# A change to a kernel

A Trainium2 kernel in raw Bass. Each change is traced through the code before it is run; then its result is given, and at the end why.

## The inputs

From the reference program:

~~~python
kernel_name = 'mk_adaln_attn_ffn_d1_seqx_r4_553b1d'
~~~

The reference program's inputs, by name, type and shape:

~~~text
x: float32 [8, 512, 256]
cond_1024: float32 [8, 256]
L0_cond_Wx: float32 [256, 256]
L0_cond_Wh: float32 [256, 256]
L0_cond_b: float32 [256]
L0_attn_A_log: float32 [64]
L0_attn_D: float32 [256]
L0_attn_C_re: float32 [256, 64]
L0_attn_C_im: float32 [256, 64]
L0_attn_log_dt: float32 [256]
L0_cond2_W_f: float32 [256, 256]
L0_cond2_b_f: float32 [256]
L0_cond2_W_i: float32 [256, 256]
L0_cond2_b_i: float32 [256]
L0_cond2_W_h: float32 [256, 256]
L0_cond2_b_h: float32 [256]
L0_ffn_router_w: float32 [256, 16]
L0_ffn_router_b: float32 [16]
L0_ffn_w_gate: float32 [16, 256, 352]
L0_ffn_w_up: float32 [16, 256, 352]
L0_ffn_w_down: float32 [16, 352, 256]
L0_ffn_sw_gate: float32 [256, 352]
L0_ffn_sw_up: float32 [256, 352]
L0_ffn_sw_down: float32 [352, 256]
~~~

## The kernel

This version passes the check below. Parts that the changes do not touch are left out, as marked.

~~~python
from contextlib import ExitStack
import concourse.bass as bass
from concourse import mybir
F32 = mybir.dt.float32
I32 = mybir.dt.int32
BF16 = mybir.dt.bfloat16
ACT = mybir.ActivationFunctionType
ALU = mybir.AluOpType
AX = mybir.AxisListType
P = 128
B, S, D = 8, 512, 256
C = D // P
TB = S // P
R = B * TB
Q = 32
J = P // Q
W = D // J
FILL = 256
G = 8
NST = 64
NH = NST // Q
NG = D // J
CG = 4
NCH = NG // CG
F = 352
FT = [(0, 128), (128, 128), (256, 96)]
NE, K = 16, 2
CAP = int(-(-1.25 * B * S * K // NE))
CT = CAP // P
HALF = CAP // 2
N = B * S
PIECES = 8
EPS = 1e-8
WARM = 16
TURNS = [[(0, t, 6, t) for t in range(4)], [(1, t, 7, t) for t in range(4)], [(c, 4, 6, c) for c in range(2)]]
EARLY = 2
def build(nc, x_tok, x_steps, h0_rec, h0_gate, wx_d, wh_d, b_rec_d, a_bc_d, a_q_d, dt_bc_d, dt_q_d, c_q_d, d_k_d,
          gate_w, gate_b, router_w, router_b, sh_gate, sh_up, sh_down, ex_gate, ex_up, ex_down,
          ident_d, consts_d, iota_t_d, tri_d, resets_d, iota_e_d, out, stage):
    k_pad = nc.dram_tensor("k_pad", [D, 2 * P], F32).ap()
    slots_in = nc.dram_tensor("slots_in", [NE * CAP, D], F32).ap()
    slots_out = nc.dram_tensor("slots_out", [NE * CAP, D], F32).ap()
    with ExitStack() as ctx:
        def sb(name, shape, dt=F32):
            return ctx.enter_context(nc.sbuf_tensor(name, shape, dt))
        def sem(name):
            return ctx.enter_context(nc.semaphore(name))
        xtok = sb("xtok", [P, R, D])
        big = sb("big", [P, R * D])
        uT = big[:, :].rearrange("p (k t b) -> p k t b", k=C, b=B)
        hidT = big[:, :].rearrange("p (c r t) -> p c r t", c=C, t=P)
        tok = sb("tok", [P, R * D])
        u_tok = tok[:, :].rearrange("p (g j r) -> p g j r", j=J, r=R)
        hid_tok = tok[:, :].rearrange("p (r d) -> p r d", d=D)
        mid = sb("mid", [P, R * D])
        x1T = mid[:, :].rearrange("p (c r t) -> p c r t", c=C, t=P)
        arena = sb("arena", [P, 11776])
        wx = sb("wx", [P, C, D])
        wh = sb("wh", [P, C, D])
        brow = sb("brow", [1, D])
        h0r = sb("h0r", [P, C, B])
        h0g = sb("h0g", [P, C, B])
        a_bc = sb("a_bc", [P, NST])
        a_q = sb("a_q", [P, NH])
        dt_bc = sb("dt_bc", [P, NG, J])
        dt_q = sb("dt_q", [P, NG])
# ... lines 67 to 75 left out
        consts = sb("consts", [P, 8])
        iota_t = sb("iota_t", [P, P])
        tri = sb("tri", [P, 2, P])
        resets = sb("resets", [P, NE, R])
        iota_e = sb("iota_e", [P, 2, NE])
        zero = sb("zero", [P, CT * D])
        xst = sb("xst", [P, 2, C, G, B])
        zt = sb("zt", [P, 2, W])
        hring = sb("hring", [P, 2 * G, C, B])
        def part(at, shape):
            n = 1
            for s in shape:
                n *= s
            v = arena[:, at:at + n]
            if len(shape) == 2:
                return v.rearrange("p (a b) -> p a b", a=shape[0])
            if len(shape) == 3:
                return v.rearrange("p (a b c) -> p a b c", a=shape[0], b=shape[1])
            if len(shape) == 4:
                return v.rearrange("p (a b c d) -> p a b c d", a=shape[0], b=shape[1], c=shape[2])
            return v
# ... lines 97 to 109 left out
        wt = part(7808, [2, R])
        lgT = part(8000, [2, 512])
        swg = part(9100, [C, F])
        swu = part(9804, [C, F])
        swd = part(10508, [3, D])
        sact3 = mid[:, 6400:7936].rearrange("p (f t) -> p f t", f=3)
        sup = mid[:, 3840:4864].rearrange("p (z t) -> p z t", z=2)
        ssil = part(8000, [2, 512])
        xg = mid[:, 0:2560].rearrange("p (z t d) -> p z t d", z=2, t=CT)
        xgT = mid[:, 2560:3840].rearrange("p (c t) -> p c t", c=C)
        eact = mid[:, 3840:5760].rearrange("p (f t) -> p f t", f=3)
        esil = mid[:, 5760:6400].rearrange("p (z t) -> p z t", z=2)
        yo = arena[:, 0:2560].rearrange("p (z t d) -> p z t d", z=2, t=CT)
        ewg = arena[:, 2560:3968].rearrange("p (z c f) -> p z c f", z=2, c=C)
        ewu = arena[:, 3968:5376].rearrange("p (z c f) -> p z c f", z=2, c=C)
        ewd = arena[:, 5376:6912].rearrange("p (z f d) -> p z f d", z=2, f=3)
        NGB = 8
        gath = mid[:, 0:NGB * D].rearrange("p (z d) -> p z d", z=NGB)
        ps = ctx.enter_context(nc.psum_tensor("ps", [P, 8, 512], F32))
        names = """s_const s_x s_ps0 s_zero s_dtm s_dta s_lam s_kq s_kqe s_kc s_kmm s_kev s_sum s_zt s_h s_xdone s_hist
            s_utr s_uev s_ust s_pa s_pe s_qa s_qe s_tmm s_st s_xc s_qmm s_y s_ytr s_x1 s_c s_out
            s_x1tr s_x1ev s_gmm s_fic s_r s_ap s_ip s_new s_q s_w s_cs s_hid s_htr s_hev s_hadd s_lg s_lge s_ltr s_z s_e s_cnt s_rank s_idx
            s_sw s_smm s_ssil s_sact s_sdn s_sacc s_sc s_zf
            s_xtr s_xev s_emm s_esil s_eact s_edn s_eev s_comb""".split()
        sems = {n: sem(n) for n in names}
        (s_const, s_x, s_ps0, s_zero, s_dtm, s_dta, s_lam, s_kq, s_kqe, s_kc, s_kmm, s_kev, s_sum, s_zt, s_h, s_xdone, s_hist,
         s_utr, s_uev, s_ust, s_pa, s_pe, s_qa, s_qe, s_tmm, s_st, s_xc, s_qmm, s_y, s_ytr, s_x1, s_c, s_out,
         s_x1tr, s_x1ev, s_gmm, s_fic, s_r, s_ap, s_ip, s_new, s_q, s_w, s_cs, s_hid, s_htr, s_hev, s_hadd, s_lg, s_lge, s_ltr, s_z, s_e, s_cnt, s_rank, s_idx,
         s_sw, s_smm, s_ssil, s_sact, s_sdn, s_sacc, s_sc, s_zf,
         s_xtr, s_xev, s_emm, s_esil, s_eact, s_edn, s_eev, s_comb) = [sems[n] for n in names]
        s_xs = [sem("s_xs0"), sem("s_xs1")]
        s_kst = sem("s_kst")
        s_late = sem("s_late")
        s_t0 = [sem("s_t00"), sem("s_t01")]
        s_yst = [sem("s_yst0"), sem("s_yst1")]
        s_ew = [sem("s_ew0"), sem("s_ew1")]
        s_xg = [sem("s_xg0"), sem("s_xg1")]
        s_g = [sem(f"s_g{i}") for i in range(NGB)]
        block = ctx.enter_context(nc.Block())
# ... lines 149 to 152 left out
        LOADED, LATE = 16 * len(loads), 16 * len(late)
        @block.sync
        def _(sp):
            for z in range(2):
                sp.dma_start(xst[:, z], x_steps[z]).then_inc(s_xs[z], 16)
            for dst, src in loads:
                sp.dma_start(dst[:], src).then_inc(s_const, 16)
            sp.wait_ge(s_zero, 1)
            sp.dma_start(k_pad[:, 0:P].rearrange("(c p) t -> p c t", p=P), zero[:, 0:C * P].rearrange("p (c t) -> p c t", c=C)).then_inc(s_kst, 16)
            sp.wait_ge(s_kst, 16)
            kv = k_pad[:, P:2 * P].rearrange("(c q j) t -> j c q t", c=J, j=CG)
            def ahead(i, z):
                sp.wait_ge(s_xdone, 2 * i + z + 1)
                sp.dma_start(xst[:, z], x_steps[bass.ds(2 * i + 2 + z, 1)].rearrange("o p k t b -> (o p) k t b")).then_inc(s_xs[z], 16)
            with sp.Fori(0, NCH) as i:
                for z in range(2):
                    ahead(i, z)
                sp.wait_ge(s_kev, i + 1)
                for j in range(CG):
                    sp.dma_start(kv[j, :, bass.ds(i, 1)].rearrange("c q t -> (c q) t"), ksb[Q * j:Q * j + J]).then_inc(s_kst, 16)
            with sp.Fori(NCH, NCH + PIECES) as i:
                for z in range(2):
                    ahead(i, z)
                sp.dma_start(xtok[:, bass.ds(i * (R // PIECES) - NCH * (R // PIECES), R // PIECES)], x_tok[:, bass.ds(i * (R // PIECES) - NCH * (R // PIECES), R // PIECES)]).then_inc(s_x, 16)
            with sp.Fori(NCH + PIECES, S // G // 2 - 1) as i:
                for z in range(2):
# ... lines 179 to 183 left out
            def toeplitz(z, chunk):
                for g in range(CG):
                    sp.dma_start(tp[:, z, g, :, 0:P], kt[:, :, bass.ds(chunk * CG + g, 1), :].rearrange("p j o t -> p j (o t)")).then_inc(s_t0[z], 16)
            for z in range(2):
                toeplitz(z, z)
            for e in range(NE):
                sp.dma_start(slots_in[e * CAP:(e + 1) * CAP].rearrange("(p t) d -> p (t d)", p=P), zero[:]).then_inc(s_zf, 16)
            with sp.Fori(1, NCH // 2) as i:
                for z in range(2):
# ... lines 193 to 199 left out
            if stage == 2:
                sp.wait_ge(s_hid, 2 * B)
                sp.dma_start(out.rearrange("p r d -> p (r d)"), big[:]).then_inc(s_out, 16)
                sp.wait_ge(s_out, 16)
                return
            sp.wait_ge(s_x1, NCH)
            sp.dma_start(swg, sh_gate).then_inc(s_sw, 16)
            sp.dma_start(swu, sh_up).then_inc(s_sw, 16)
            sp.dma_start(swd, sh_down).then_inc(s_sw, 16)
            def weights(z, e):
                sp.dma_start(ewg[:, z], ex_gate[bass.ds(e, 1)].rearrange("o p c f -> (o p) c f")).then_inc(s_ew[z], 16)
                sp.dma_start(ewu[:, z], ex_up[bass.ds(e, 1)].rearrange("o p c f -> (o p) c f")).then_inc(s_ew[z], 16)
                sp.dma_start(ewd[:, z], ex_down[bass.ds(e, 1)].rearrange("o p c f -> (o p) c f")).then_inc(s_ew[z], 16)
            def inputs(z, e):
                sp.dma_start(xg[:, z], slots_in[bass.ds(e * CAP, CAP)].rearrange("(t p) d -> p t d", p=P)).then_inc(s_xg[z], 16)
            sp.wait_ge(s_idx, 1)
            for z in range(2):
                weights(z, z)
            sp.wait_ge(s_sc, 16 * R * K)
            for z in range(2):
                inputs(z, z)
            def results(z, e):
                sp.dma_start(slots_out[bass.ds(e * CAP, CAP)].rearrange("(t p) d -> p t d", p=P), yo[:, z]).then_inc(s_yst[z], 16)
            with sp.Fori(0, NE // 2 - 1) as i:
                for z in range(2):
                    sp.wait_ge(s_xtr, 6 * i + 3 * z + 3)
                    inputs(z, 2 * i + z + 2)
                    sp.wait_ge(s_edn, 10 * i + 5 * z + 5)
                    weights(z, 2 * i + z + 2)
                    sp.wait_ge(s_eev, 10 * i + 5 * z + 5)
                    results(z, 2 * i + z)
            for z in range(2):
                sp.wait_ge(s_eev, 5 * (NE - 2 + z) + 5)
                results(z, NE - 2 + z)
            for r in range(R):
                sp.wait_ge(s_comb, 2 * r + 2)
                sp.dma_start(out[:, r], xtok[:, r]).then_inc(s_out, 16)
            sp.wait_ge(s_out, 16 * R)
        @block.gpsimd
        def _(pool):
            pool.memset(zero[:], 0.0).then_inc(s_zero, 1)
            def decay_args(z, chunk, done):
                d = dta_q[:, bass.ds(CG * chunk, CG), :].rearrange("p g h -> p (g h)")
                pool.tensor_tensor(qx[:, z], d.unsqueeze(2).to_broadcast([P, CG * NH, P]), iota_t[:].unsqueeze(1).to_broadcast([P, CG * NH, P]), ALU.mult).then_inc(done, 1)
            def power_args(z, chunk):
                pool.tensor_tensor(tp[:, z, :, :, P:P + NST].rearrange("p g j n -> p (g j) n"), dt_bc[:, bass.ds(CG * chunk, CG), :].rearrange("p g j -> p (g j)").unsqueeze(2).to_broadcast([P, CG * J, NST]),
                                   a_bc[:].unsqueeze(1).to_broadcast([P, CG * J, NST]), ALU.mult).then_inc(s_pa, 1)
            pool.wait_ge(s_const, LOADED)
            pool.wait_ge(s_dta, 1)
            decay_args(0, 0, s_kq)
            with pool.Fori(1, NCH) as i:
                pool.wait_ge(s_zero, 1)
                pool.wait_ge(s_kmm, i)
                decay_args(0, i, s_kq)
# ... lines 254 to 259 left out
            def conv_args(s, z):
                pool.wait_ge(s_zero, 1)
                pool.wait_ge(s_tmm, s + 1)
                power_args(z, s + 2)
                pool.wait_ge(s_zero, 1)
                pool.wait_ge(s_qmm, 2 * s + 2)
                decay_args(z, s + 2, s_qa)
# ... lines 267 to 269 left out
            if stage == 1:
                return
            def gate_products(n, b, z, first):
                v = lambda m: gbuf[:, z, m]
                pool.wait_ge(s_zero, 1)
                pool.wait_ge(s_r, n + 1)
                pool.tensor_tensor(v(4), v(0), v(2), ALU.mult).then_inc(s_ap, 1)
                pool.tensor_tensor(v(5), v(1), v(2), ALU.mult).then_inc(s_ip, 1)
                if not first:
                    hidden_sum(n - 1, b - (1 - z), 1 - z)
                pool.wait_ge(s_zero, 1)
                pool.wait_ge(s_ip, n + 1)
                pool.wait_ge(s_fic, 3 * n + 3)
                pool.tensor_tensor(v(5), v(5), v(3), ALU.mult).then_inc(s_new, 1)
                pool.wait_ge(s_zero, 1)
                pool.wait_ge(s_q, n + 1)
                pool.wait_ge(s_new, n + 1)
                pool.tensor_tensor(v(5), v(5), v(7), ALU.mult).then_inc(s_w, 1)
            def hidden_sum(n, b, z):
                pool.wait_ge(s_zero, 1)
                pool.wait_ge(s_cs, n + 1)
                pool.tensor_tensor(hidT[:, z, bass.ds(TB * b, TB), :].rearrange("p r t -> p (r t)"), gbuf[:, z, 7], gbuf[:, z, 6], ALU.add).then_inc(s_hid, 1)
            for z in range(2):
                gate_products(z, 0, z, z == 0)
# ... lines 294 to 299 left out
            for n in range(2 * B):
                b, c = n // 2, n % 2
                pool.wait_ge(s_hev, n + 1)
                pool.tensor_tensor(xtok[:, 4 * b:4 * b + 4, c * P:(c + 1) * P], xtok[:, 4 * b:4 * b + 4, c * P:(c + 1) * P],
                                   hid_tok[:, 4 * b:4 * b + 4, c * P:(c + 1) * P], ALU.add).then_inc(s_hadd, 1)
            for b in range(EARLY):
                for f, (f0, fw) in enumerate(FT):
                    nf = 3 * b + f
                    pool.wait_ge(s_ssil, nf + 1)
                    if b >= 1:
                        pool.wait_ge(s_sdn, b)
                    pool.tensor_tensor(sact3[0:fw, f], ssil[0:fw, nf % 2], sup[0:fw, nf % 2], ALU.mult).then_inc(s_sact, 1)
            pool.wait_ge(s_zf, 16 * NE)
            pool.wait_ge(s_idx, 1)
            for r in range(R):
                for k in range(K):
                    pool.indirect_dma_start(out=slots_in[:, :], out_offset=bass.IndirectOffsetOnAxis(ap=idx[:, k, r:r + 1], axis=0),
                                            in_=hid_tok[:, r, :], in_offset=None, bounds_check=NE * CAP - 1, oob_is_err=False).then_inc(s_sc, 16)
            for z in range(2):
                pool.wait_ge(s_yst[z], 8 * NE)
            for n in range(K * R):
                r, k = n // 2, n % 2
                if n >= NGB:
                    pool.wait_ge(s_comb, n - NGB + 1)
                pool.indirect_dma_start(out=gath[:, n % NGB], out_offset=None, in_=slots_out[:, :],
                                        in_offset=bass.IndirectOffsetOnAxis(ap=idx[:, 2 + k, r:r + 1], axis=0)).then_inc(s_g[n % NGB], 16)
        @block.tensor
        def _(pe):
            pe.wait_ge(s_ps0, 1)
            pe.wait_ge(s_zero, 1)
            zero16 = zero[:].bitcast(BF16)
            def keep_up(columns):
                nc.tensor.matmul(ps[:, 6, 0:columns], zero16[:, 0:P], zero16[:, 0:columns], start=True, stop=True)
            def kernel_sums():
                for h in range(NH):
                    for j in range(CG):
                        last = nc.tensor.matmul(ps[Q * j:Q * j + J, 2, 0:P], cblk[:, j, h], qx[:, 0, NH * j + h], start=h == 0, stop=h == NH - 1, tile_position=(0, Q * j))
                last.then_inc(s_kmm, 1)
            def xpart(bank, t):
                for k in range(C):
                    for j in range(J):
                        nc.tensor.matmul(ps[Q * j:Q * j + B, bank, t * W:(t + 1) * W], xst[:, bank, k, t], wx[:, k, j * W:(j + 1) * W],
                                         start=t == 0 and k == 0, stop=False, skip_group_check=True, tile_position=(0, Q * j))
                for j in range(J):
                    last = nc.tensor.matmul(ps[Q * j:Q * j + B, bank, t * W:(t + 1) * W], tri[0:1, 1, 0:B], brow[:, j * W:(j + 1) * W],
                                            start=False, stop=False, skip_group_check=True, tile_position=(0, Q * j))
                return last
# ... lines 347 to 352 left out
            last.then_inc(s_xdone, 1)
            def steps(i, bank, more, kernel):
                for t in range(G):
                    n = bank * G + t
# ... lines 357 to 374 left out
            IT = S // G // 2
# ... lines 376 to 423 left out
            def by_time(s, z, wait):
                pe.wait_ge(s_y, 2 * s + 2)
                if wait:
                    pe.wait_ge(s_x1, s - 1)
                for g in range(CG):
                    last = nc.tensor.transpose(ps[:, 4 + z, g * P:(g + 1) * P], ysb[:, z, g], ident[:])
                last.then_inc(s_ytr, 1)
                for _ in range(2):
                    keep_up(512)
# ... lines 433 to 450 left out
            def x1_turned(b):
                for c in range(C):
                    if b >= 3:
                        pe.wait_ge(s_hev, 2 * (b - 3) + c + 1)
                    elif b >= 1:
                        pe.wait_ge(s_x1ev, 2 * (b - 1) + c + 1)
                    for tb in range(TB):
                        last = nc.tensor.transpose(ps[:, 6 + c, tb * P:(tb + 1) * P], xtok[:, 4 * b + tb, c * P:(c + 1) * P], ident[:])
                    last.then_inc(s_x1tr, 1)
            def hid_turned(b):
                pe.wait_ge(s_hid, 2 * b + 2)
                for c in range(C):
                    pe.wait_ge(s_x1ev, min(2 * (b + 2) + c + 1, 2 * B))
                    if b >= B - 2:
                        pe.wait_ge(s_hev, 2 * (b - 1) + c + 1)
                    for tb in range(TB):
                        last = nc.tensor.transpose(ps[:, 6 + c, tb * P:(tb + 1) * P], hidT[:, c, 4 * b + tb, :], ident[:])
                    last.then_inc(s_htr, 1)
# ... lines 469 to 500 left out
            for b in range(B):
                for f, (f0, fw) in enumerate(FT):
                    if nf >= 2:
                        pe.wait_ge(s_sact, nf - 1)
                    for h, w in enumerate((swg, swu)):
                        for c in range(C):
                            last = nc.tensor.matmul(ps[0:fw, 2 * h + nf % 2, :], w[:, c, f0:f0 + fw], hidT[:, c, 4 * b:4 * b + 4, :].rearrange("p r t -> p (r t)"), start=c == 0, stop=c == C - 1)
                    last.then_inc(s_smm, 1)
                    nf += 1
                pe.wait_ge(s_sact, nf)
# ... lines 511 to 516 left out
                if b == 0:
# ... lines 518 to 520 left out
                    last.then_inc(s_rank, 1)
            def inputs_turned(i, z, units):
                pe.wait_ge(s_xg[z], 16 * i + 16)
                for u in units:
                    if u == 2:
                        pe.wait_ge(s_xev, 6 * i + 3 * z + 1)
                    for c, t, bank, at in TURNS[u]:
                        last = nc.tensor.transpose(ps[:, bank, at * P:(at + 1) * P], xg[:, z, t, c * P:(c + 1) * P], ident[:])
                    last.then_inc(s_xtr, 1)
            def expert(i, z, first, more):
                pe.wait_ge(s_xev, 6 * i + 3 * z + 3)
                pe.wait_ge(s_ew[z], 48 * i + 48)
                for m in range(6):
                    hf, f = m // 3, m % 3
                    f0, fw = FT[f]
                    if not (first and m < 2):
                        pe.wait_ge(s_eact, 12 * i + 6 * z + m - 1)
                    for h, w in enumerate((ewg, ewu)):
                        for c in range(C):
                            last = nc.tensor.matmul(ps[0:fw, 2 * h + m % 2, 0:HALF], w[:, z, c, f0:f0 + fw], xgT[:, c, hf * HALF:(hf + 1) * HALF], start=c == 0, stop=c == C - 1)
                    last.then_inc(s_emm, 1)
                if more:
                    inputs_turned(i + z, 1 - z, (0, 1))
                for t in range(CT):
                    pe.wait_ge(s_eact, 12 * i + 6 * z + (3 if (t + 1) * P <= HALF else 6))
                    if not (first and t < 2):
                        pe.wait_ge(s_eev, 10 * i + 5 * z + t - 1)
                    for f, (f0, fw) in enumerate(FT):
                        last = nc.tensor.matmul(ps[:, 4 + (z + t) % 2, 0:D], eact[0:fw, f, t * P:(t + 1) * P], ewd[0:fw, z, f], start=f == 0, stop=f == 2)
                    last.then_inc(s_edn, 1)
                    if more and t == 0:
                        inputs_turned(i + z, 1 - z, (2,))
            inputs_turned(0, 0, (0, 1, 2))
            for z in range(2):
                expert(0, z, z == 0, True)
            with pe.Fori(1, NE // 2 - 1) as i:
                for z in range(2):
                    expert(i, z, False, True)
# ... lines 559 to 561 left out
        def _(act):
# ... lines 563 to 570 left out
            def steps(i, kernel):
                for n in range(2 * G):
                    act.wait_ge(s_zt, 2 * G * i + n + 1)
                    nc.scalar.activation(hring[:, n], zt[:, n % 2].rearrange("p (k q) -> p k q", k=C)[:, :, 0:B], ACT.Tanh).then_inc(s_h, 1)
                    if kernel and 2 <= n < 2 + CG * NH:
                        if n == 2:
                            act.wait_ge(s_kq, i + 1)
                        last = nc.scalar.activation(qx[:, 0, n - 2], qx[:, 0, n - 2], ACT.Exp, scale=-1.0)
                        if n == 1 + CG * NH:
                            last.then_inc(s_kqe, 1)
# ... lines 581 to 584 left out
            def powers(s, z):
                act.wait_ge(s_pa, s + 1)
                nc.scalar.activation(tp[:, z, :, :, P:P + NST], tp[:, z, :, :, P:P + NST], ACT.Exp, scale=consts[:, 4:5]).then_inc(s_pe, 1)
            def decays(s, z):
                act.wait_ge(s_qa, s + 1)
                nc.scalar.activation(qx[:, z], qx[:, z], ACT.Exp, scale=-1.0).then_inc(s_qe, 1)
            def sums_out(s, z, wait):
                if wait:
                    act.wait_ge(s_ytr, s - 1)
                for hb in range(2):
                    act.wait_ge(s_qmm, 2 * s + hb + 1)
                    nc.scalar.activation(ysb[:, z, 2 * hb:2 * hb + 2], ps[:, 2 * z + hb, 0:2 * (P + NST)].rearrange("p (g t) -> p g t", g=2)[:, :, 0:P], ACT.Copy).then_inc(s_y, 1)
# ... lines 597 to 613 left out
            def x1_out(b):
                for c in range(C):
                    act.wait_ge(s_zero, 1)
                    act.wait_ge(s_x1tr, 2 * b + c + 1)
                    nc.scalar.activation(x1T[:, c, bass.ds(TB * b, TB), :], ps[:, 6 + c, :].rearrange("p (r t) -> p r t", r=TB), ACT.Copy).then_inc(s_x1ev, 1)
            def gates(n, z, wait):
                act.wait_ge(s_gmm, n + 1)
                if wait:
                    act.wait_ge(s_new, n - 1)
                for q, function in enumerate((ACT.Sigmoid, ACT.Sigmoid, ACT.Identity)):
                    nc.scalar.activation(gbuf[:, z, q if q < 2 else 3], ps[:, 3 * z + q, :], function, bias=gb[:, q, z:z + 1]).then_inc(s_fic, 1)
            def hid_out(b):
                for c in range(C):
                    act.wait_ge(s_zero, 1)
                    act.wait_ge(s_htr, 2 * b + c + 1)
                    nc.scalar.activation(hid_tok[:, bass.ds(TB * b, TB), c * P:(c + 1) * P], ps[:, 6 + c, :].rearrange("p (r d) -> p r d", r=TB), ACT.Copy).then_inc(s_hev, 1)
            x1_out(0)
            x1_out(1)
# ... lines 632 to 645 left out
            act.wait_ge(s_hid, 2 * B)
            nc.scalar.activation(lgT, ps[:, 0:2, :], ACT.Copy).then_inc(s_lge, 1)
            act.wait_ge(s_z, 1)
            nc.scalar.activation(rt[:, 1], rt[:, 1], ACT.Exp).then_inc(s_e, 1)
            act.preload_act_table(ACT.Silu)
            for nf in range(3 * B):
                fw = FT[nf % 3][1]
                act.wait_ge(s_smm, nf + 1)
                if nf >= 2:
                    act.wait_ge(s_sact, nf - 1)
                silu = nc.scalar.activation(ssil[0:fw, nf % 2], ps[0:fw, nf % 2, :], ACT.Silu)
                if nf < 3 * EARLY:
                    silu = nc.scalar.activation(sup[0:fw, nf % 2], ps[0:fw, 2 + nf % 2, :], ACT.Copy)
                silu.then_inc(s_ssil, 1)
            def expert(i, z, first):
                for m in range(6):
                    fw = FT[m % 3][1]
                    act.wait_ge(s_emm, 12 * i + 6 * z + m + 1)
                    if not (first and m < 2):
                        act.wait_ge(s_eact, 12 * i + 6 * z + m - 1)
                    nc.scalar.activation(esil[0:fw, m % 2], ps[0:fw, m % 2, 0:HALF], ACT.Silu).then_inc(s_esil, 1)
                for t in range(CT):
                    act.wait_ge(s_edn, 10 * i + 5 * z + t + 1)
                    if t == 0 and not first_two(i, z, first):
                        act.wait_ge(s_yst[z], 16 * i)
                    nc.scalar.activation(yo[:, z, t], ps[:, 4 + (z + t) % 2, 0:D], ACT.Copy).then_inc(s_eev, 1)
            def first_two(i, z, first):
                return isinstance(i, int) and i == 0
            expert(0, 0, True)
            expert(0, 1, False)
            with act.Fori(1, NE // 2) as i:
                for z in range(2):
                    expert(i, z, False)
        @block.vector
        def _(dve):
            chain = [0]
            def link(ins):
                ins.then_inc(s_c, 1)
                chain[0] = chain[0] + 1
                dve.wait_ge(s_c, chain[0])
            nc.vector.memset(ps[:, 0:4], 0.0).then_inc(s_ps0, 1)
            dve.wait_ge(s_const, LOADED)
            nc.vector.memset(xc[:], 0.0)
            nc.vector.tensor_copy(hring[:, 2 * G - 1], h0r[:]).then_inc(s_h, 1)
            dve.wait_ge(s_dtm, 4)
            nc.vector.tensor_tensor(dta_q[:], dt_q[:].unsqueeze(2).to_broadcast([P, NG, NH]), a_q[:].unsqueeze(1).to_broadcast([P, NG, NH]), ALU.mult).then_inc(s_dta, 1)
            def kernel_states(i):
                c = c_q[:, bass.ds(CG * i, CG), :].rearrange("p g h -> p (g h)")
                nc.vector.tensor_tensor(cblk.rearrange("p g h j -> p (g h) j"), c.unsqueeze(2).to_broadcast([P, CG * NH, J]), consts[:, 0:J].unsqueeze(1).to_broadcast([P, CG * NH, J]), ALU.mult).then_inc(s_kc, 1)
            def kernel_out(i):
                dve.wait_ge(s_kmm, i + 1)
                dve.wait_ge(s_kst, 16 * CG * i + 16)
                nc.vector.tensor_scalar(ksb[:, 1:P], ps[:, 2, 1:P], 1.0, None, ALU.mult)
                nc.vector.tensor_tensor(ksb[:, 0:1], ps[:, 2, 0:1], d_k[:, bass.ds(i, 1)], ALU.add).then_inc(s_kev, 1)
            IT = S // G // 2
            def keep(i, half):
                dve.wait_ge(s_h, 2 * G * i + G * half + G + 1)
                nc.vector.tensor_scalar(uT[:, :, bass.ds(i * (-2 * G) + (S - G - G * half), G), :], hring[:, G * half:G * half + G][:, ::-1].rearrange("p t k b -> p k t b"), 1.0, None, ALU.mult).then_inc(s_hist, 1)
            def turn(i, n):
                dve.wait_ge(s_sum, 2 * G * i + n + 1)
                bank, t = n // G, n % G
                nc.vector.transpose(zt[:, n % 2], ps[:, bank, t * W:(t + 1) * W]).then_inc(s_zt, 1)
            def steps(i, kernel):
                for n in range(2 * G):
                    turn(i, n)
                    if n == G:
                        keep(i, 0)
                    if kernel and n == 4:
                        kernel_states(i)
                    if kernel and n == 13:
                        kernel_out(i)
                keep(i, 1)
# ... lines 718 to 731 left out
            def states(z, chunk):
                nc.vector.tensor_scalar(ust[:, z].rearrange("p g j r -> p (g j r)"), u_tok[:, bass.ds(CG * chunk, CG)].rearrange("p g j r -> p (g j r)"), 1.0, None, ALU.mult).then_inc(s_ust, 1)
# ... lines 734 to 746 left out
            def add_x(chunk, z):
                dve.wait_ge(s_ytr, chunk + 1)
                for j in range(J):
                    xv = xtok[:, :, bass.ds(NG * j + CG * chunk, CG)].rearrange("p r g -> p g r")
                    last = nc.vector.tensor_tensor(xv, ps[:, 4 + z, :].rearrange("p (g j r) -> p j g r", g=CG, j=J)[:, j], xv, ALU.add)
                last.then_inc(s_x1, 1)
            dve.wait_ge(s_uev, 16)
            dve.wait_ge(s_x, 16 * PIECES)
            PER = 5
# ... lines 756 to 777 left out
            def sums(n, z):
                dve.wait_ge(s_w, n + 1)
                nc.vector.tensor_tensor_scan(gbuf[:, z, 7], gbuf[:, z, 5], zeros, 0.0, ALU.add, ALU.add).then_inc(s_cs, 1)
            def gate(n, b, z, first):
                v = lambda m: gbuf[:, z, m]
                dve.wait_ge(s_fic, 3 * n + 2)
                link(nc.vector.scalar_tensor_tensor(v(2), v(0), EPS, v(1), ALU.add, ALU.add))
                nc.vector.reciprocal(v(2), v(2)).then_inc(s_r, 1)
                if not first:
                    sums(n - 1, 1 - z)
                dve.wait_ge(s_ap, n + 1)
                link(nc.vector.tensor_scalar(v(4), v(4), EPS, None, ALU.add))
                nc.vector.tensor_tensor_scan(v(7)[:, ::-1], v(4)[:, ::-1], zeros, 1.0, ALU.mult, ALU.add).then_inc(s_q, 1)
                nc.vector.tensor_tensor_scan(v(6), v(4), zeros, h0g[:, z, bass.ds(b, 1)], ALU.mult, ALU.add)
# ... lines 792 to 802 left out
            def shared_sum(b):
                dve.wait_ge(s_sdn, b + 1)
                dve.wait_ge(s_hadd, 2 * b + 2)
                for q in range(2):
                    last = nc.vector.tensor_tensor(xtok[:, 4 * b + 2 * q:4 * b + 2 * q + 2, :], ps[:, 4 + q, :].rearrange("p (r d) -> p r d", r=2), xtok[:, 4 * b + 2 * q:4 * b + 2 * q + 2, :], ALU.add)
                last.then_inc(s_sacc, 1)
# ... lines 809 to 818 left out
            link(nc.vector.tensor_reduce(row(0), v(0), AX.X, ALU.max))
            nc.vector.tensor_tensor(v(1), v(0), wide(0), ALU.subtract).then_inc(s_z, 1)
            dve.wait_ge(s_e, 1)
            link(nc.vector.tensor_reduce(row(1), v(1), AX.X, ALU.add))
# ... lines 823 to 856 left out
            last.then_inc(s_idx, 1)
            for b in range(1, B):
                if b >= EARLY:
                    for f, (f0, fw) in enumerate(FT):
                        nf = 3 * b + f
                        dve.wait_ge(s_ssil, nf + 1)
                        dve.wait_ge(s_sdn, b)
                        nc.vector.tensor_tensor(sact3[0:fw, f], ssil[0:fw, nf % 2], ps[0:fw, 2 + nf % 2, :], ALU.mult).then_inc(s_sact, 1)
                shared_sum(b)
            def inputs_out(i, z, first):
                for u, tiles in enumerate(TURNS):
                    dve.wait_ge(s_xtr, 6 * i + 3 * z + u + 1)
                    if u == 0 and not first:
                        dve.wait_ge(s_emm, 12 * i + 6 * z)
                    c, t, bank, at = tiles[0]
                    n = len(tiles)
                    if u < 2:
                        ins = nc.vector.tensor_copy(xgT[:, u, 0:n * P], ps[:, bank, 0:n * P])
                    else:
                        ins = nc.vector.tensor_copy(xgT[:, :, t * P:(t + 1) * P], ps[:, bank, at * P:(at + n) * P].rearrange("p (c t) -> p c t", c=C))
                    ins.then_inc(s_xev, 1)
            def expert(i, z, first, more):
                for m in range(6):
                    hf, f = m // 3, m % 3
                    fw = FT[f][1]
                    dve.wait_ge(s_esil, 12 * i + 6 * z + m + 1)
                    if m == 0 and not first:
                        dve.wait_ge(s_edn, 10 * i + 5 * z)
                    nc.vector.tensor_tensor(eact[0:fw, f, hf * HALF:(hf + 1) * HALF], esil[0:fw, m % 2], ps[0:fw, 2 + m % 2, 0:HALF], ALU.mult).then_inc(s_eact, 1)
                if more:
                    inputs_out(i + z, 1 - z, False)
            inputs_out(0, 0, True)
            for z in range(2):
                expert(0, z, z == 0, True)
            with dve.Fori(1, NE // 2 - 1) as i:
                for z in range(2):
                    expert(i, z, False, True)
            for z in range(2):
                expert(NE // 2 - 1, z, False, z == 0)
            for n in range(K * R):
                r, k = n // 2, n % 2
                dve.wait_ge(s_g[n % NGB], 16 * (n // NGB) + 16)
                if k == 1:
                    dve.wait_ge(s_comb, n)
                nc.vector.scalar_tensor_tensor(xtok[:, r], gath[:, n % NGB], wt[:, k, r:r + 1], xtok[:, r], ALU.mult, ALU.add).then_inc(s_comb, 1)
STAGE = 0
def kernel(x, cond_1024, L0_cond_Wx, L0_cond_Wh, L0_cond_b, L0_attn_A_log, L0_attn_D, L0_attn_C_re, L0_attn_C_im,
           L0_attn_log_dt, L0_cond2_W_f, L0_cond2_b_f, L0_cond2_W_i, L0_cond2_b_i, L0_cond2_W_h, L0_cond2_b_h,
# ... lines 905 to 910 left out
    def rows(w):
        return np.asarray(w).reshape(C, P, -1).transpose(1, 0, 2)
    def rec(w):
        return np.asarray(w).reshape(J, C, Q, -1).transpose(0, 2, 1, 3).reshape(P, C, -1)
    def down(w):
        w = np.asarray(w)
        w = np.concatenate([w, np.zeros((3 * P - F, D), f32)])
        return w.reshape(3, P, D).transpose(1, 0, 2)
# ... lines 919 to 930 left out
    arrays = {
# ... lines 932 to 939 left out
        "a_q": np.tile(a_log.reshape(NH, Q).T, (J, 1)),
# ... lines 941 to 963 left out
    args = [nc.dram_tensor(n, a.shape, mybir.dt.from_np(a.dtype), kind="ExternalInput").ap() for n, a in arrays.items()]
    out = nc.dram_tensor("out", [P, R, D], F32, kind="ExternalOutput").ap()
# ... lines 966 to 971 left out
~~~

## The check

Each version is built for the chip and then run in the instruction-level simulator with its race detector on. The run must end, and the outputs must be finite and agree with the reference within bounds. A version can fail by a data race, a semaphore race, a deadlock, NaN or inf, wrong values, a read of memory that it has not written, or a refusal by the build. The simulator fills memory that was never written with NaN and refuses most reads of bytes that still belong to an earlier tile. The race detector takes semaphore waits and drains, with what follows from them, as order. Queue order serves between TensorE's matmuls and transposes, except in the row-tile case below; on another engine it does not order a compute instruction's write after an earlier compute instruction's read, whatever the distance. It also counts as data races, when nothing orders them, two engines on one PSUM bank and 32-partition quadrant, reads included; two matmuls from different row tiles of one tiling mode into one bank and quadrant; and two Pool instructions in which different Q7 cores both read or both write the same 16 partitions, the cores being counted from each operand's start partition. A wait on an engine's compute instruction covers its earlier compute instructions. Most reads of SBUF or PSUM bytes last written under another tensor's name are refused, padding included.

## Change 1, to the kernel above

~~~diff
--- before.py
+++ after.py
@@ -4,6 +4,7 @@
 F32 = mybir.dt.float32
 I32 = mybir.dt.int32
 BF16 = mybir.dt.bfloat16
+F32R = mybir.dt.float32r
 ACT = mybir.ActivationFunctionType
 ALU = mybir.AluOpType
 AX = mybir.AxisListType
@@ -28,6 +29,7 @@
 CAP = int(-(-1.25 * B * S * K // NE))
 CT = CAP // P
 HALF = CAP // 2
+EW = 2 * C * F + 3 * D
 N = B * S
 PIECES = 8
 EPS = 1e-8
@@ -46,15 +48,6 @@
         def sem(name):
             return ctx.enter_context(nc.semaphore(name))
         xtok = sb("xtok", [P, R, D])
-        big = sb("big", [P, R * D])
-        uT = big[:, :].rearrange("p (k t b) -> p k t b", k=C, b=B)
-        hidT = big[:, :].rearrange("p (c r t) -> p c r t", c=C, t=P)
-        tok = sb("tok", [P, R * D])
-        u_tok = tok[:, :].rearrange("p (g j r) -> p g j r", j=J, r=R)
-        hid_tok = tok[:, :].rearrange("p (r d) -> p r d", d=D)
-        mid = sb("mid", [P, R * D])
-        x1T = mid[:, :].rearrange("p (c r t) -> p c r t", c=C, t=P)
-        arena = sb("arena", [P, 11776])
         wx = sb("wx", [P, C, D])
         wh = sb("wh", [P, C, D])
         brow = sb("brow", [1, D])
@@ -82,6 +75,16 @@
         xst = sb("xst", [P, 2, C, G, B])
         zt = sb("zt", [P, 2, W])
         hring = sb("hring", [P, 2 * G, C, B])
+        shared = ExitStack()
+        big = shared.enter_context(nc.sbuf_tensor("big", [P, R * D], F32))
+        uT = big[:, :].rearrange("p (k t b) -> p k t b", k=C, b=B)
+        hidT = big[:, :].rearrange("p (c r t) -> p c r t", c=C, t=P)
+        tok = shared.enter_context(nc.sbuf_tensor("tok", [P, R * D], F32))
+        u_tok = tok[:, :].rearrange("p (g j r) -> p g j r", j=J, r=R)
+        hid_tok = tok[:, :].rearrange("p (r d) -> p r d", d=D)
+        mid = shared.enter_context(nc.sbuf_tensor("mid", [P, R * D], F32))
+        x1T = mid[:, :].rearrange("p (c r t) -> p c r t", c=C, t=P)
+        arena = shared.enter_context(nc.sbuf_tensor("arena", [P, 11776], F32))
         def part(at, shape):
             n = 1
             for s in shape:
@@ -116,27 +119,43 @@
         sup = mid[:, 3840:4864].rearrange("p (z t) -> p z t", z=2)
         ssil = part(8000, [2, 512])
         xg = mid[:, 0:2560].rearrange("p (z t d) -> p z t d", z=2, t=CT)
-        xgT = mid[:, 2560:3840].rearrange("p (c t) -> p c t", c=C)
-        eact = mid[:, 3840:5760].rearrange("p (f t) -> p f t", f=3)
-        esil = mid[:, 5760:6400].rearrange("p (z t) -> p z t", z=2)
+        esil = mid[:, 5120:5760].rearrange("p (z t) -> p z t", z=2)
+        eprod = mid[:, 5760:6400].rearrange("p (z t) -> p z t", z=2)
         yo = arena[:, 0:2560].rearrange("p (z t d) -> p z t d", z=2, t=CT)
-        ewg = arena[:, 2560:3968].rearrange("p (z c f) -> p z c f", z=2, c=C)
-        ewu = arena[:, 3968:5376].rearrange("p (z c f) -> p z c f", z=2, c=C)
-        ewd = arena[:, 5376:6912].rearrange("p (z f d) -> p z f d", z=2, f=3)
+        ew = arena[:, 2560:2560 + 2 * EW].rearrange("p (z w) -> p z w", z=2)
         NGB = 8
         gath = mid[:, 0:NGB * D].rearrange("p (z d) -> p z d", z=NGB)
+        shared.close()
+        def place(name, shape, dt=F32R):
+            return ctx.enter_context(nc.sbuf_tensor(name, shape, dt))
+        eact_hi = place("eact_hi", [P, 3, CAP])
+        eact_lo = place("eact_lo", [P, 3, CAP])
+        ew_lo1 = place("ew_lo1", [P, EW])
+        place("big_rest", [P, R * D - 6 * CAP - EW], F32)
+        ew_hi = place("ew_hi", [P, 2, EW])
+        ew_lo0 = place("ew_lo0", [P, EW])
+        place("tok_rest", [P, R * D - 3 * EW], F32)
+        place("mid_front", [P, 2 * CT * D], F32)
+        xgT_hi = place("xgT_hi", [P, C, CAP])
+        xgT_lo = place("xgT_lo", [P, C, CAP])
+        place("mid_rest", [P, R * D - 2 * CT * D - 2 * C * CAP], F32)
+        place("arena_all", [P, 11776], F32)
+        ew_lo = (ew_lo0, ew_lo1)
+        gate_of = lambda w: w[:, 0:C * F].rearrange("p (c f) -> p c f", c=C)
+        up_of = lambda w: w[:, C * F:2 * C * F].rearrange("p (c f) -> p c f", c=C)
+        down_of = lambda w: w[:, 2 * C * F:EW].rearrange("p (f d) -> p f d", f=3)
         ps = ctx.enter_context(nc.psum_tensor("ps", [P, 8, 512], F32))
         names = """s_const s_x s_ps0 s_zero s_dtm s_dta s_lam s_kq s_kqe s_kc s_kmm s_kev s_sum s_zt s_h s_xdone s_hist
             s_utr s_uev s_ust s_pa s_pe s_qa s_qe s_tmm s_st s_xc s_qmm s_y s_ytr s_x1 s_c s_out
             s_x1tr s_x1ev s_gmm s_fic s_r s_ap s_ip s_new s_q s_w s_cs s_hid s_htr s_hev s_hadd s_lg s_lge s_ltr s_z s_e s_cnt s_rank s_idx
             s_sw s_smm s_ssil s_sact s_sdn s_sacc s_sc s_zf
-            s_xtr s_xev s_emm s_esil s_eact s_edn s_eev s_comb""".split()
+            s_xtr s_xhi s_xev s_whi s_wlo s_emm s_esil s_eact s_ehi s_elo s_edn s_eev s_comb""".split()
         sems = {n: sem(n) for n in names}
         (s_const, s_x, s_ps0, s_zero, s_dtm, s_dta, s_lam, s_kq, s_kqe, s_kc, s_kmm, s_kev, s_sum, s_zt, s_h, s_xdone, s_hist,
          s_utr, s_uev, s_ust, s_pa, s_pe, s_qa, s_qe, s_tmm, s_st, s_xc, s_qmm, s_y, s_ytr, s_x1, s_c, s_out,
          s_x1tr, s_x1ev, s_gmm, s_fic, s_r, s_ap, s_ip, s_new, s_q, s_w, s_cs, s_hid, s_htr, s_hev, s_hadd, s_lg, s_lge, s_ltr, s_z, s_e, s_cnt, s_rank, s_idx,
          s_sw, s_smm, s_ssil, s_sact, s_sdn, s_sacc, s_sc, s_zf,
-         s_xtr, s_xev, s_emm, s_esil, s_eact, s_edn, s_eev, s_comb) = [sems[n] for n in names]
+         s_xtr, s_xhi, s_xev, s_whi, s_wlo, s_emm, s_esil, s_eact, s_ehi, s_elo, s_edn, s_eev, s_comb) = [sems[n] for n in names]
         s_xs = [sem("s_xs0"), sem("s_xs1")]
         s_kst = sem("s_kst")
         s_late = sem("s_late")
@@ -207,9 +226,9 @@
             sp.dma_start(swu, sh_up).then_inc(s_sw, 16)
             sp.dma_start(swd, sh_down).then_inc(s_sw, 16)
             def weights(z, e):
-                sp.dma_start(ewg[:, z], ex_gate[bass.ds(e, 1)].rearrange("o p c f -> (o p) c f")).then_inc(s_ew[z], 16)
-                sp.dma_start(ewu[:, z], ex_up[bass.ds(e, 1)].rearrange("o p c f -> (o p) c f")).then_inc(s_ew[z], 16)
-                sp.dma_start(ewd[:, z], ex_down[bass.ds(e, 1)].rearrange("o p c f -> (o p) c f")).then_inc(s_ew[z], 16)
+                sp.dma_start(gate_of(ew[:, z]), ex_gate[bass.ds(e, 1)].rearrange("o p c f -> (o p) c f")).then_inc(s_ew[z], 16)
+                sp.dma_start(up_of(ew[:, z]), ex_up[bass.ds(e, 1)].rearrange("o p c f -> (o p) c f")).then_inc(s_ew[z], 16)
+                sp.dma_start(down_of(ew[:, z]), ex_down[bass.ds(e, 1)].rearrange("o p c f -> (o p) c f")).then_inc(s_ew[z], 16)
             def inputs(z, e):
                 sp.dma_start(xg[:, z], slots_in[bass.ds(e * CAP, CAP)].rearrange("(t p) d -> p t d", p=P)).then_inc(s_xg[z], 16)
             sp.wait_ge(s_idx, 1)
@@ -224,7 +243,7 @@
                 for z in range(2):
                     sp.wait_ge(s_xtr, 6 * i + 3 * z + 3)
                     inputs(z, 2 * i + z + 2)
-                    sp.wait_ge(s_edn, 10 * i + 5 * z + 5)
+                    sp.wait_ge(s_wlo, 2 * i + z + 1)
                     weights(z, 2 * i + z + 2)
                     sp.wait_ge(s_eev, 10 * i + 5 * z + 5)
                     results(z, 2 * i + z)
@@ -315,6 +334,18 @@
                 for k in range(K):
                     pool.indirect_dma_start(out=slots_in[:, :], out_offset=bass.IndirectOffsetOnAxis(ap=idx[:, k, r:r + 1], axis=0),
                                             in_=hid_tok[:, r, :], in_offset=None, bounds_check=NE * CAP - 1, oob_is_err=False).then_inc(s_sc, 16)
+            def weights_lo(i, z, wait):
+                pool.wait_ge(s_zero, 1)
+                pool.wait_ge(s_whi, 2 * i + z + 1)
+                if wait:
+                    pool.wait_ge(s_edn, 10 * i + 5 * z - 5)
+                pool.tensor_tensor(ew_lo[z][:], ew[:, z], ew_hi[:, z].bitcast(F32), ALU.subtract).then_inc(s_wlo, 1)
+            pool.wait_ge(s_smm, 3 * B)
+            for z in range(2):
+                weights_lo(0, z, False)
+            with pool.Fori(1, NE // 2) as i:
+                for z in range(2):
+                    weights_lo(i, z, True)
             for z in range(2):
                 pool.wait_ge(s_yst[z], 8 * NE)
             for n in range(K * R):
@@ -529,24 +560,27 @@
                     last.then_inc(s_xtr, 1)
             def expert(i, z, first, more):
                 pe.wait_ge(s_xev, 6 * i + 3 * z + 3)
-                pe.wait_ge(s_ew[z], 48 * i + 48)
+                pe.wait_ge(s_wlo, 2 * i + z + 1)
                 for m in range(6):
                     hf, f = m // 3, m % 3
                     f0, fw = FT[f]
                     if not (first and m < 2):
                         pe.wait_ge(s_eact, 12 * i + 6 * z + m - 1)
-                    for h, w in enumerate((ewg, ewu)):
+                    for h, of in enumerate((gate_of, up_of)):
                         for c in range(C):
-                            last = nc.tensor.matmul(ps[0:fw, 2 * h + m % 2, 0:HALF], w[:, z, c, f0:f0 + fw], xgT[:, c, hf * HALF:(hf + 1) * HALF], start=c == 0, stop=c == C - 1)
+                            for p, (w, v) in enumerate(((ew_hi[:, z], xgT_hi), (ew_hi[:, z], xgT_lo), (ew_lo[z], xgT_hi))):
+                                last = nc.tensor.matmul(ps[0:fw, 2 * h + m % 2, 0:HALF], of(w)[:, c, f0:f0 + fw], v[:, c, hf * HALF:(hf + 1) * HALF],
+                                                        start=c == 0 and p == 0, stop=c == C - 1 and p == 2)
                     last.then_inc(s_emm, 1)
                 if more:
                     inputs_turned(i + z, 1 - z, (0, 1))
                 for t in range(CT):
-                    pe.wait_ge(s_eact, 12 * i + 6 * z + (3 if (t + 1) * P <= HALF else 6))
+                    pe.wait_ge(s_elo, 12 * i + 6 * z + (3 if (t + 1) * P <= HALF else 6))
                     if not (first and t < 2):
                         pe.wait_ge(s_eev, 10 * i + 5 * z + t - 1)
                     for f, (f0, fw) in enumerate(FT):
-                        last = nc.tensor.matmul(ps[:, 4 + (z + t) % 2, 0:D], eact[0:fw, f, t * P:(t + 1) * P], ewd[0:fw, z, f], start=f == 0, stop=f == 2)
+                        for p, (a, w) in enumerate(((eact_hi, ew_hi[:, z]), (eact_hi, ew_lo[z]), (eact_lo, ew_hi[:, z]))):
+                            last = nc.tensor.matmul(ps[:, 4 + (z + t) % 2, 0:D], a[0:fw, f, t * P:(t + 1) * P], down_of(w)[0:fw, f], start=f == 0 and p == 0, stop=f == 2 and p == 2)
                     last.then_inc(s_edn, 1)
                     if more and t == 0:
                         inputs_turned(i + z, 1 - z, (2,))
@@ -657,25 +691,63 @@
                 if nf < 3 * EARLY:
                     silu = nc.scalar.activation(sup[0:fw, nf % 2], ps[0:fw, 2 + nf % 2, :], ACT.Copy)
                 silu.then_inc(s_ssil, 1)
-            def expert(i, z, first):
+            def weights_hi(i, z, parts):
+                if 0 in parts:
+                    act.wait_ge(s_ew[z], 48 * i + 48)
+                for p in parts:
+                    at = (gate_of, up_of, down_of)[p]
+                    last = nc.scalar.activation(at(ew_hi[:, z]), at(ew[:, z]), ACT.Copy)
+                if 2 in parts:
+                    last.then_inc(s_whi, 1)
+            def inputs_hi(i, z, units):
+                for u in units:
+                    act.wait_ge(s_xtr, 6 * i + 3 * z + u + 1)
+                    c, t, bank, at = TURNS[u][0]
+                    n = len(TURNS[u])
+                    if u < 2:
+                        ins = nc.scalar.activation(xgT_hi[:, u, 0:n * P], ps[:, bank, 0:n * P], ACT.Copy)
+                    else:
+                        ins = nc.scalar.activation(xgT_hi[:, :, t * P:(t + 1) * P], ps[:, bank, at * P:(at + n) * P].rearrange("p (c t) -> p c t", c=C), ACT.Copy)
+                    ins.then_inc(s_xhi, 1)
+            def expert(i, z, first, more):
+                def product_hi(m):
+                    hf, f = m // 3, m % 3
+                    fw = FT[f][1]
+                    act.wait_ge(s_eact, 12 * i + 6 * z + m + 1)
+                    nc.scalar.activation(eact_hi[0:fw, f, hf * HALF:(hf + 1) * HALF], eprod[0:fw, m % 2], ACT.Copy).then_inc(s_ehi, 1)
+                def results_out(t):
+                    act.wait_ge(s_edn, 10 * i + 5 * z + t + 1)
+                    if t == 0 and not isinstance(i, int) or t == 0 and i > 0:
+                        act.wait_ge(s_yst[z], 16 * i)
+                    nc.scalar.activation(yo[:, z, t], ps[:, 4 + (z + t) % 2, 0:D], ACT.Copy).then_inc(s_eev, 1)
                 for m in range(6):
                     fw = FT[m % 3][1]
                     act.wait_ge(s_emm, 12 * i + 6 * z + m + 1)
                     if not (first and m < 2):
                         act.wait_ge(s_eact, 12 * i + 6 * z + m - 1)
                     nc.scalar.activation(esil[0:fw, m % 2], ps[0:fw, m % 2, 0:HALF], ACT.Silu).then_inc(s_esil, 1)
-                for t in range(CT):
-                    act.wait_ge(s_edn, 10 * i + 5 * z + t + 1)
-                    if t == 0 and not first_two(i, z, first):
-                        act.wait_ge(s_yst[z], 16 * i)
-                    nc.scalar.activation(yo[:, z, t], ps[:, 4 + (z + t) % 2, 0:D], ACT.Copy).then_inc(s_eev, 1)
-            def first_two(i, z, first):
-                return isinstance(i, int) and i == 0
-            expert(0, 0, True)
-            expert(0, 1, False)
-            with act.Fori(1, NE // 2) as i:
-                for z in range(2):
-                    expert(i, z, False)
+                    if m >= 1:
+                        product_hi(m - 1)
+                    if more and m >= 3:
+                        weights_hi(i + z, 1 - z, (m - 3,))
+                product_hi(5)
+                if more:
+                    inputs_hi(i + z, 1 - z, (0, 1))
+                results_out(0)
+                if more:
+                    inputs_hi(i + z, 1 - z, (2,))
+                for t in range(1, CT):
+                    results_out(t)
+            act.wait_ge(s_sc, 16 * R * K)
+            weights_hi(0, 0, (0, 1, 2))
+            inputs_hi(0, 0, (0, 1, 2))
+            for z in range(2):
+                expert(0, z, z == 0, True)
+            with act.Fori(1, NE // 2 - 1) as i:
+                for z in range(2):
+                    expert(i, z, False, True)
+            for z in range(2):
+                expert(NE // 2 - 1, z, False, z == 0)
         @block.vector
         def _(dve):
             chain = [0]
@@ -863,29 +935,36 @@
                         dve.wait_ge(s_sdn, b)
                         nc.vector.tensor_tensor(sact3[0:fw, f], ssil[0:fw, nf % 2], ps[0:fw, 2 + nf % 2, :], ALU.mult).then_inc(s_sact, 1)
                 shared_sum(b)
-            def inputs_out(i, z, first):
+            def inputs_lo(i, z):
                 for u, tiles in enumerate(TURNS):
-                    dve.wait_ge(s_xtr, 6 * i + 3 * z + u + 1)
-                    if u == 0 and not first:
-                        dve.wait_ge(s_emm, 12 * i + 6 * z)
+                    dve.wait_ge(s_xhi, 6 * i + 3 * z + u + 1)
                     c, t, bank, at = tiles[0]
                     n = len(tiles)
                     if u < 2:
-                        ins = nc.vector.tensor_copy(xgT[:, u, 0:n * P], ps[:, bank, 0:n * P])
+                        ins = nc.vector.tensor_tensor(xgT_lo[:, u, 0:n * P], ps[:, bank, 0:n * P], xgT_hi[:, u, 0:n * P].bitcast(F32), ALU.subtract)
                     else:
-                        ins = nc.vector.tensor_copy(xgT[:, :, t * P:(t + 1) * P], ps[:, bank, at * P:(at + n) * P].rearrange("p (c t) -> p c t", c=C))
+                        ins = nc.vector.tensor_tensor(xgT_lo[:, :, t * P:(t + 1) * P], ps[:, bank, at * P:(at + n) * P].rearrange("p (c t) -> p c t", c=C),
+                                                      xgT_hi[:, :, t * P:(t + 1) * P].bitcast(F32), ALU.subtract)
                     ins.then_inc(s_xev, 1)
             def expert(i, z, first, more):
-                for m in range(6):
+                def product_lo(m):
                     hf, f = m // 3, m % 3
                     fw = FT[f][1]
+                    dve.wait_ge(s_ehi, 12 * i + 6 * z + m + 1)
+                    at = slice(hf * HALF, (hf + 1) * HALF)
+                    nc.vector.tensor_tensor(eact_lo[0:fw, f, at], eprod[0:fw, m % 2], eact_hi[0:fw, f, at].bitcast(F32), ALU.subtract).then_inc(s_elo, 1)
+                for m in range(6):
+                    fw = FT[m % 3][1]
                     dve.wait_ge(s_esil, 12 * i + 6 * z + m + 1)
-                    if m == 0 and not first:
-                        dve.wait_ge(s_edn, 10 * i + 5 * z)
-                    nc.vector.tensor_tensor(eact[0:fw, f, hf * HALF:(hf + 1) * HALF], esil[0:fw, m % 2], ps[0:fw, 2 + m % 2, 0:HALF], ALU.mult).then_inc(s_eact, 1)
+                    if not (first and m < 2):
+                        dve.wait_ge(s_elo, 12 * i + 6 * z + m - 1)
+                    nc.vector.tensor_tensor(eprod[0:fw, m % 2], esil[0:fw, m % 2], ps[0:fw, 2 + m % 2, 0:HALF], ALU.mult).then_inc(s_eact, 1)
+                    if m >= 1:
+                        product_lo(m - 1)
+                product_lo(5)
                 if more:
-                    inputs_out(i + z, 1 - z, False)
-            inputs_out(0, 0, True)
+                    inputs_lo(i + z, 1 - z)
+            inputs_lo(0, 0)
             for z in range(2):
                 expert(0, z, z == 0, True)
             with dve.Fori(1, NE // 2 - 1) as i:
~~~

### Trace

1. Hunks, in order:
- `F32R` and `EW` are added.
- `big`, `tok`, `mid`, `arena` move to an ExitStack `shared`.
- `esil` moves; `eprod` and `ew` are new; after `shared.close()` come `eact_hi/lo`, `ew_lo0/1`, `ew_hi`, `xgT_hi/lo`.
- New semaphores `s_xhi s_whi s_wlo s_ehi s_elo`.
- SP loads into `ew` and waits on `s_wlo` instead of `s_edn`.
- Pool gains `weights_lo`.
- TensorE issues three float32r matmuls per product and waits on `s_wlo`, `s_elo`.
- ScalarE gains `weights_hi`, `inputs_hi`, `product_hi`.
- VectorE gains `inputs_lo`, `product_lo`; its `s_emm` and `s_edn` waits go.

2. Layout, in fp32 elements. CAP=640, CT=5, HALF=320, EW=1408+768=2176, R*D=8192. `ew` is arena 2560:6912, the span of the old three views. The pieces total 3×8192+11776, as before. Placed over the freed range: `big` holds `eact_hi` 0:1920, `eact_lo` 1920:3840, `ew_lo1` 3840:6016, rest 2176. `tok` holds `ew_hi` 0:4352, `ew_lo0` 4352:6528, rest 1664. `mid` holds `xgT_hi` 2560:3840, `xgT_lo` 3840:5120. `esil` 5120:5760, `eprod` 5760:6400, `sact3` 6400:7936, `xg` 0:2560 and `gath` 0:2048 all fall in filler that is never written under the new names. Lines 97 to 109 are left out.

3. Is `hid_tok` overwritten while still read? The scatter DMAs read it; `act.wait_ge(s_sc, 16 * R * K)` stands before `weights_hi(0, 0, ...)`. Pool's `s_hadd` adds read it too. Elements 0:6528 are rows 0 to 25, so b up to 6, which needs `s_hadd` at 14. ScalarE at nf=23 waits `s_sact >= 22`. The 22nd increment is VectorE's nf=21 (b=7, f=0), issued after `shared_sum(6)` waited `s_hadd >= 14`. The b=7 adds read 7168:8192, inside `tok_rest`. Pool's write of `ew_lo0` inherits both orders through `s_whi`.

4. `hidT` in `big` is last read by the shared-expert matmuls, `s_smm` = 24. `pool.wait_ge(s_smm, 3 * B)` guards `ew_lo1`. ScalarE waited `s_smm >= 24` at nf=23 before any `eact_hi` write; `eact_lo` follows through `s_ehi`. `sup` (3840:4864) lies under `xgT_lo`; Pool read it for nf 0 to 5, covered by `s_sact >= 22` and then `s_xhi`.

5. First writes under each name. `weights_hi` parts 0, 1, 2 cover all 2176 elements of a slot on 128 partitions. Their source is fully loaded, since `down` pads to 3*P rows of zeros. `ew_lo[z][:]` is written whole. `xgT_hi/lo`: units 0 and 1 write columns 0:512 of c=0 and 1, unit 2 writes 512:640 of both. `eact_hi/lo` are written and read on `0:fw` only, 96 for f=2. The `.bitcast(F32)` reads keep the tensor's name.

6. Weight chain, with e=2i+z. `s_whi` and `s_wlo` reach e+1 for expert e.
- ScalarE waits `s_ew[1-z] >= 48*(i+z)+48`: in e=0 that is `s_ew[1] >= 48`, in e=1 `s_ew[0] >= 96`, in e=14 `s_ew[1] >= 384`, eight loads of 48.
- Writing `ew_hi[:, 1-z]` at m>=3: its readers were expert e-1's matmuls, covered by the `s_emm` wait of expert e, and Pool's `weights_lo(e-1)`, covered because TensorE waited `s_wlo >= e+1`.
- `weights_lo` waits `s_edn >= 10*i+5*z-5`: 5 for e=2, 70 for e=15, the last down matmul of e-2, which read `ew_lo[z]`.
- SP reloads `ew[:, z]` after `s_wlo >= e+1`. That follows Pool's read and, through `s_whi`, ScalarE's read and its `s_ew` wait, so no `s_ew` increment overtakes a wait.

7. Banks 6 and 7. The Trainium skill, PSUM — Partial Sum Buffer, counts a ScalarE read against a VectorE read of one bank as a collision. For each unit VectorE waits `s_xhi >= 3e+u+1`, after ScalarE's read of that bank. Unit 2 rewrites bank 6 after `pe.wait_ge(s_xev, 6 * i + 3 * z + 1)`, and ScalarE reads it after `s_xtr`; VectorE may then still be on bank 7. Units 0 and 1 of e+1 follow TensorE's wait `s_xev >= 3e+3`. The removed `s_emm` wait is replaced by `s_xtr`: the transposes come after expert e's gate matmuls, and a wait on them covers the earlier readers of `xgT`.

8. Products. `eprod[m % 2]` is rewritten after `s_elo >= 6e+m-1`, which is `product_lo(m-2)`: e=0, m=2 waits 1; e=1, m=0 waits 5 (m=4 of e=0, slot 0). That instruction waited `s_ehi`, so ScalarE's read is covered too. `esil` and banks 0 to 3 keep the `s_eact >= 6e+m-1` waits. The removed `s_edn` wait: `eact_hi` of e follows the `s_emm` wait of e, later on TensorE than the down matmuls of e-1. VectorE's earlier read of `eact_hi` is covered by `s_eact`. Down matmuls wait `s_elo` 6e+3 for t=0, 1 (columns up to 256) and 6e+6 for t=2 to 4.

9. Is there a cycle? ScalarE: silu m, then `product_hi(m-1)` needs `eprod` m-1, which needs silu m-1 and `product_lo(m-3)`, both earlier. TensorE after t=0 waits `s_xev >= 3(e+1)+1`; that needs `inputs_hi(0, 1)`, placed before `results_out(0)`. `inputs_hi(2)` follows it and needs only that transpose. Weights for e+1 are issued in SP's trip e-1, needing `s_xtr >= 3e`, `s_wlo >= e` and results of e-2, all earlier than expert e. `s_yst[z] >= 16*i` is skipped at i=0 and is 112 at i=7, met by results of e-2. Pool's `s_smm` wait comes after its early `s_sact` products. Totals: `s_whi` 1+15=16 against Pool's last wait of 16; `s_xhi` 48.

10. Legality and values. Pool touches SBUF only, on 128 partitions from 0. Each VectorE subtraction has at most one PSUM input; two SBUF inputs start at partition 0. Both matmul operands are float32r, outputs are 320 or 256 fp32 columns in one bank, `start` is on the first matmul only (c=0 or f=0, p=0). The same PSUM page records that float32r matmuls ran on trn2 silicon with the column group forced to 0xf. On float32r as an output of Pool, VectorE or ScalarE the Trainium skill does not say. The sums hi·hi + hi·lo + lo·hi omit only lo·lo, a second-order term; gate pairs `(ew_lo[z], xgT_hi)` and down pairs `(eact_lo, ew_hi)` are matched correctly.

11. No printed line yields a race, a cycle or an unwritten read. The open points are the build's handling of float32r outputs and of views used after `shared.close()`. The riskiest new access is ScalarE's write of `ew_hi` over `hid_tok`, closed by `act.wait_ge(s_sc, 16 * R * K)` together with the `s_sact >= 22` chain of step 3. The forecast is a pass, with a build refusal the likeliest alternative.

Verdict before the run: it passes the check (chance of passing: 68 in 100).

### Result

The version passed the check.

## Why change 1 passed

A near version failed with a data race:

~~~text
RaceCondition: Single-core race (core 0)
WRITE(mid) without proper synchronization with prior op READ(mid) which is DVE instruction #1077, but this WRITE is only synchronized with DVE instructions through #1075.
Prior Instruction I-6101 : DVE TensorTensor wait:S[s_ehi]>=1 out=[dt.float32r@eact_lo_set:[[1920, 128], [1, 320]]] in=[dt.float32@mid_set+5760:[[8192, 128], [1, 320]], dt.float32@eact_hi_set:[[1920, 128], [1, 320]]] op=AluOpType.subtract  update:S[s_elo]++1
[cut]
~~~

From that version to this one:

~~~diff
--- before.py
+++ after.py
@@ -947,5 +947,5 @@
                                                       xgT_hi[:, :, t * P:(t + 1) * P].bitcast(F32), ALU.subtract)
                     ins.then_inc(s_xev, 1)
-            def expert(i, z, more):
+            def expert(i, z, first, more):
                 def product_lo(m):
                     hf, f = m // 3, m % 3
@@ -957,4 +957,6 @@
                     fw = FT[m % 3][1]
                     dve.wait_ge(s_esil, 12 * i + 6 * z + m + 1)
+                    if not (first and m < 2):
+                        dve.wait_ge(s_elo, 12 * i + 6 * z + m - 1)
                     nc.vector.tensor_tensor(eprod[0:fw, m % 2], esil[0:fw, m % 2], ps[0:fw, 2 + m % 2, 0:HALF], ALU.mult).then_inc(s_eact, 1)
                     if m >= 1:
@@ -965,10 +967,10 @@
             inputs_lo(0, 0)
             for z in range(2):
-                expert(0, z, True)
+                expert(0, z, z == 0, True)
             with dve.Fori(1, NE // 2 - 1) as i:
                 for z in range(2):
-                    expert(i, z, True)
-            for z in range(2):
-                expert(NE // 2 - 1, z, z == 0)
+                    expert(i, z, False, True)
+            for z in range(2):
+                expert(NE // 2 - 1, z, False, z == 0)
             for n in range(K * R):
                 r, k = n // 2, n % 2
~~~

The place most exposed is the new two-slot buffer `eprod`, a view of `mid` starting at element 5760. VectorE writes `eprod[0:fw, m % 2]`, reads it again in `product_lo(m)`, and overwrites the same slot at m+2. Read and overwrite are on one engine, and the check's rule is that outside TensorE queue order does not order a compute instruction's write after an earlier compute instruction's read.

The near version lacked `dve.wait_ge(s_elo, 12 * i + 6 * z + m - 1)`. Its message names the prior read: I-6101 waits `s_ehi>=1`, writes `eact_lo` and reads `mid_set+5760`, which is `product_lo(0)` of the first expert on slot 0. The write is cut from the message. It is likely the m=2 multiply, the next VectorE write to that slot. There it waited only `s_esil >= 3`, and ScalarE's silu for m=2 had waited `s_eact >= 1`, which reaches VectorE's m=0 multiply and nothing later. That fits "only synchronized with DVE instructions through #1075" against a read at #1077.

In this version the m=2 multiply waits `s_elo >= 1`, the increment on I-6101 itself. At the next expert's m=0 the value is 5, `product_lo(4)`, slot 0 again. That instruction had waited `s_ehi`, so ScalarE's read of the slot is covered too. The chip was not run.

The trace in hindsight. Step 8 decided it: the `s_elo` values 1 and 5 recount correctly and are the wait the near version lacked. Step 11 ranked `ew_hi` over `hid_tok` as riskiest, whereas the fault a run shows is the `eprod` rewrite. Step 2 rested on a guess that the new tensors land on the freed range in order, with the arena parts left out. Step 4's 24 increments of `s_smm` rest on a partly printed loop. The pass settles that the build accepts float32r outputs on Pool, VectorE and ScalarE, and views used after `shared.close()`. How those outputs round on the chip is not run.

To carry over. When a change adds a ring buffer that VectorE both reads and later overwrites, check for a semaphore wait that covers its own earlier read of that slot, on the first reuse and across the outer loop's boundary. Of VectorE's own reads, a wait on another engine covers only those that engine had waited for, directly or through a chain of other engines' waits.
